# A change to a kernel

A Trainium2 kernel in raw Bass. Each change is traced through the code before it is run; then its result is given, and at the end why.

## The inputs

From the reference program:

~~~python
kernel_name = 'mk_seq_postln_d2_jaxref_r8_e1a34d'
~~~

The reference program's inputs, by name, type and shape:

~~~text
L0_attn_x: float32 [2, 512, 256]
L0_attn_Wq: float32 [256, 256]
L0_attn_Wk: float32 [256, 256]
L0_attn_Wv: float32 [256, 256]
L0_attn_Wo: float32 [256, 256]
L0_ffn_SU_ug: float32 [256]
L0_ffn_SU_dp: float32 [1024]
L0_ffn_Wscale_ug: float32 [2048]
L0_ffn_Wscale_dp: float32 [256]
L0_ffn_W_up: float32 [1024, 256]
L0_ffn_W_gate: float32 [1024, 256]
L0_ffn_W_down: float32 [256, 1024]
L1_attn_w_qkv: float32 [3072, 256]
L1_attn_w_out: float32 [256, 2048]
L1_attn_q_norm_w: float32 [64]
L1_attn_k_norm_w: float32 [64]
L1_ffn_w_gate: float32 [1024, 256]
L1_ffn_w_up: float32 [1024, 256]
L1_ffn_w_down: float32 [256, 1024]
~~~

## The kernel

This version passes the check below. Parts that the changes do not touch are left out, as marked.

~~~python
from contextlib import ExitStack
import numpy as np
import concourse.bass as bass
from concourse import mybir
ALU = mybir.AluOpType
ACT = mybir.ActivationFunctionType
AX = mybir.AxisListType
F32 = mybir.dt.float32
F32R = mybir.dt.float32r
BF16 = mybir.dt.bfloat16
P = 128
B, T, C = 2, 512, 256
KB = C // P
TT = T // P
LN_EPS = 1e-5
H0, HD0 = 16, 16
HG = 4
NHG = H0 // HG
ATTN_THRESHOLD, ATTN_EPS = -0.1, 1e-6
W0_AT = [0, 512, 896, 1152]
W0_COLS = 1280
PART_BLOCKS = [[0], [1], [2, 3]]
PART_AT = [(W0_AT[kbs[0]], sum(T - kb * P for kb in kbs)) for kbs in PART_BLOCKS]
INTER = 1024
NI = INTER // P
KV, REP, HD1 = 8, 4, 64
WIN = 64
NQ = T // WIN
GW = (REP + 1) * HD1
GV = GW + HD1
GN = GW + HD1
RMS_EPS = 1e-6
MASKED = -1e30
NIT = B * KV
TENSOR_PASS = [("turn1q", 4, 1), ("out1", 6, 0), ("turn_p", 5, 0), ("turn1q", 4, 0), ("turn1k", 4), ("proj1", 1, 0),
    ("proj1", 1, 1), ("turn_p", 5, 2), ("turn_p", 5, 1), ("scores1", 4, 0), ("pv1", 5, 0), ("scores1", 4, 1),
    ("proj1", 1, 2), ("turn_p", 5, 3), ("proj1", 1, 3), ("out1", 6, 1), ("pv1", 5, 1)]
SCALAR_PASS = [("turn1q", 4, 1), ("squares", 2), ("turn1k", 4), ("turn1q", 4, 0), ("turn_p", 5, 0), ("turn_p", 5, 1),
    ("proj1", 1, 1), ("turn_p", 5, 2), ("proj1", 1, 0), ("exps", 4, 0), ("pv1", 5, 0), ("exps", 4, 1), ("proj1", 1,
    2), ("wout", 5), ("turn_p", 5, 3), ("proj1", 1, 3), ("exps", 4, 2), ("exps", 4, 3), ("pv1", 5, 1)]
VECTOR_PASS = [("turn1q", 4, 1), ("values1", 2), ("turn1k", 4), ("turn1q", 4, 0), ("rope_sums", 3), ("probs", 5, 3),
    ("maxima", 4, 0), ("maxima", 4, 1), ("square_sums", 2), ("normed", 3), ("pv1", 5, 0), ("maxima", 4, 2), ("maxima",
    4, 3), ("probs", 4, 0), ("probs", 4, 1), ("cosines", 2), ("probs", 4, 2), ("pv1", 5, 1)]
GPSIMD_PASS = [("rms_inverses", 3), ("sines", 2), ("wout", 5)]
PASSES = NIT + max(step[1] for step in TENSOR_PASS + SCALAR_PASS + VECTOR_PASS + GPSIMD_PASS)
OUT_BEHIND = max(step[1] for step in TENSOR_PASS if step[0] == "out1")
EARLY_AT = [NI + 5, NI + 6, NI + 7]
EARLY = len(EARLY_AT)
SLOTS = 3
FLAG = 2
RING = 6
FFN1_CHUNKS = [("ug1", c) for c in range(4)] + [("down1", c) for c in range(2)]
WOUT_FIRST = NIT + 1 - next(step[1] for step in SCALAR_PASS if step[0] == "wout")
CHUNKS = ([("x", 0, "split", "dve"), ("w0", 0, "split", "dve"), ("sel", 0, "copy", "dve"),
           ("sel", 1, "copy", "dve"), ("w0", 1, "split", "dve"), ("x", 1, "split", "dve"),
           ("had", 0, "copy", "dve"), ("down0", 0, "tree", "dve"), ("down0", 1, "tree", "dve")]
          + [("ug0", c, "pair", "dve") for c in range(4)]
          + [("msk", 0, "copy", "dve"), ("eye", 0, "copy", "dve")]
          + [("qkv", g, "split", "pool") for g in range(KV)]
          + [("wout", i, "split", "pool") for i in range(WOUT_FIRST)]
          + [ch + ("split", "pool") for i in range(len(FFN1_CHUNKS))
             for ch in [FFN1_CHUNKS[i]] + [("wout", WOUT_FIRST + i)] * (WOUT_FIRST + i < NIT)])
LOADS = [k for k, ch in enumerate(CHUNKS) if ch[2] != "tree"]
CHUNK_NO = {(name, c): k for k, (name, c, _, _) in enumerate(CHUNKS)}
CHUNK_COLS = {"x": 1024, "w0": 1024, "sel": 1024, "had": P, "down0": 1024, "ug0": 1024, "msk": 1024, "eye": P,
              "qkv": KB * GV, "wout": 512, "ug1": 1024, "down1": 1024}
def counted(k, wanted):
    return sum(1 for ch in CHUNKS[:k + 1] if wanted(ch))
def has(i):
    return 0 <= i < NIT
def program_steps():
    s = [("chunk", ("x", 0)), ("chunk", ("w0", 0)), ("chunk", ("sel", 0)), ("chunk", ("sel", 1)), ("qk0", 0),
         ("chunk", ("w0", 1)), ("stack0", 0, 0), ("v0", 0), ("tree",), ("chunk", ("x", 1)), ("chunk", ("had", 0))]
    for n in range(B * NHG + 1):
        now, last, then = divmod(n, NHG), divmod(n - 1, NHG), divmod(n + 1, NHG)
        if n == 1:
            s.append(("chunk", ("down0", 0)))
        if 2 <= n <= 5:
            s.append(("pair", n - 2))
        for part in range(3):
            if n < B * NHG:
                s.append(("scores0",) + now + (part,))
            if n and part < 2:
                s.append(("pv0",) + last + (part,))
            if n == 1 and part == 0:
                s.append(("prep_down", 0))
        if n == 1:
            s.append(("chunk", ("down0", 1)))
        if 2 <= n <= 5:
            s.append(("chunk", ("ug0", n - 2)))
        if n + 1 < B * NHG:
            if n + 1 == NHG:
# ... lines 93 to 144 left out
STEPS = program_steps()
def post_ln_two_layers(nc, dram, out):
    with ExitStack() as ctx:
        def sem(name):
            return ctx.enter_context(nc.semaphore(name))
        def place(scope, name, shape, dt=F32):
            return scope.enter_context(nc.sbuf_tensor(name, [P] + shape, dt))
        def keep(name, shape, dt=F32):
            return place(ctx, name, shape, dt)
# ... lines 154 to 178 left out
        ri0 = keep("row_inverse0", [TT, HG])
        with ExitStack() as s:
            ug0h = place(s, "ug0_high", [4, 1024], F32R)
            ug0l = place(s, "ug0_low", [4, 1024], F32R)
            dn0h = place(s, "down0_high", [2, 1024], F32R)
            dn0l = place(s, "down0_low", [2, 1024], F32R)
            end_a = nc.sbuf_base
        with ExitStack() as s:
            place(s, "below_tree", [4096], F32)
            tree = place(s, "down_tree", [2, NI, C], F32)
        with ExitStack() as s:
            qn = place(s, "roped", [TT, GN], F32)
            wol = place(s, "wout_low", [2, 2, C], F32R)
            qth = place(s, "q_t_high", [2, NQ, 2, WIN], F32R)
            qtl = place(s, "q_t_low", [2, NQ, 2, WIN], F32R)
            kth = place(s, "k_t_high", [2, T], F32R)
            ktl = place(s, "k_t_low", [2, T], F32R)
            pr = place(s, "probs", [4, 4, P], F32)
            end_b = nc.sbuf_base
        hold_a = keep("place_a", [(max(end_a, end_b) - nc.sbuf_base + 3) // 4])
        with ExitStack() as s:
            wt = place(s, "weights_t", [2, HG, W0_COLS], F32)
            sel = place(s, "selectors", [2, 1024], F32R)
            end_a = nc.sbuf_base
        with ExitStack() as s:
            qkvh = place(s, "qkv_high", [KV, KB * GV], F32R)
            qkvl = place(s, "qkv_low", [KV, KB * GV], F32R)
            end_b = nc.sbuf_base
        with ExitStack() as s:
# ... lines 208 to 230 left out
            pl = place(s, "prep_low", [1024], F32R)
        with ExitStack() as s:
            v1 = place(s, "v1_rows", [5, 2, TT, HD1], F32)
            rot1 = place(s, "rope_cos_part", [TT, GW], F32)
            ssq = place(s, "square_sums", [TT * (REP + 1)], F32)
            rr = place(s, "rms_inverse", [2, TT * (REP + 1)], F32)
            negm = place(s, "minus_max", [4, 4], F32)
            psum1 = place(s, "prob_sums", [4, 4], F32)
            pinv = place(s, "prob_inverse", [4, 4], F32)
            place(s, "until_w0_ends", [(w0_end - nc.sbuf_base) // 4])
            ffn0_at = nc.sbuf_base
            prt = place(s, "probs_t", [4, 512], F32)
            ah = place(s, "out1_t_high", [2, T], F32R)
            al = place(s, "out1_t_low", [2, T], F32R)
            woh = place(s, "wout_high", [2, 2, C], F32R)
            ffn1_at = nc.sbuf_base
            qraw = place(s, "qkv_rows", [2, TT, GV], F32)
            rot2 = place(s, "rope_sin_part", [TT, GW], F32)
            sq = place(s, "squares", [TT, GW], F32)
            cos5 = place(s, "cos_weighted", [TT, GW], F32)
            sin5 = place(s, "sin_weighted", [TT, GW], F32)
        with ExitStack() as s:
            place(s, "below_tables", [(ffn1_at - base_c) // 4])
            ctab = place(s, "cos_sin_table", [2, TT, HD1], F32)
            nw = place(s, "norm_weights", [2, GW], F32)
        ffn_buffers = []
        for layer, at in ((0, ffn0_at), (1, ffn1_at)):
# ... lines 258 to 262 left out
        ps = ctx.enter_context(nc.psum_tensor("psum", [P, 8, 512], F32))
# ... lines 264 to 266 left out
        ch_hi = sem("chunk_high")
        ch_lo = {"dve": sem("chunk_low_dve"), "pool": sem("chunk_low_pool")}
        const_in = {name: sem("in_" + name) for name in
                    ("identity", "sign_ug", "sign_dp", "scale_ug", "scale_dp")}
# ... lines 271 to 274 left out
        tables_in = sem("tables_in")
# ... lines 276 to 284 left out
        xn_done = sem("x_rows_ready")
        hi_done = sem("high_of_bank")
        w_mask = sem("weights0_masked")
        tree_done = sem("tree_done")
        dn_hi = sem("down0_high_done")
        dn_lo = sem("down0_low_done")
        hh_done, hl_done = sem("hidden_high_done"), sem("hidden_low_done")
# ... lines 292 to 294 left out
        qn_done = sem("roped_done")
        v1_done = sem("v1_done")
        mx_done = [sem(f"minus_max_done{c}") for c in range(TT)]
        pr_done = [sem(f"probs_done{c}") for c in range(TT)]
        job = {}
        fills = [0] * 8
        ring_at = [0]
        def chunk_wait(eng, key):
            k = CHUNK_NO[key]
            kind, low = CHUNKS[k][2:]
            if kind != "copy":
                eng.wait_ge(ch_hi, counted(k, lambda c: c[2] != "copy"))
            eng.wait_ge(ch_lo[low], counted(k, lambda c: c[3] == low))
        def emptied(eng, *keys):
            for key in keys:
                bank, n = job[key]
                eng.wait_ge(emptied_[bank], n + 1)
        after_out = {}
        unmarked = []
        hi_no = {}
        block = ctx.enter_context(nc.Block())
        @block.tensor
        def _(pe):
            def claim(key, bank=None):
                if bank is None:
                    bank = ring_at[0] % RING
                    ring_at[0] += 1
                job[key] = (bank, fills[bank])
                if fills[bank]:
                    pe.wait_ge(emptied_[bank], fills[bank])
                fills[bank] += 1
                for out in unmarked:
                    after_out[out] = key
                unmarked.clear()
                return ps[:, bank, :], full[bank]
            def three(o, a, b_, first, last, **kw):
                (ah_, al_), (bh_, bl_) = a, b_
                nc.tensor.matmul(o, ah_, bh_, start=first, stop=False, **kw)
                nc.tensor.matmul(o, ah_, bl_, start=False, stop=False, **kw)
                return nc.tensor.matmul(o, al_, bh_, start=False, stop=last, **kw)
            acc = {}
            def x_ready(layer, b):
                if layer == 0:
                    chunk_wait(pe, ("x", b))
                else:
                    emptied(pe, *[("xt", layer, b, kb) for kb in range(KB)])
            def qk0(b):
                x_ready(0, b)
                chunk_wait(pe, ("w0", 0))
                for z in range(2):
                    for m in range(KB):
                        o, done = claim(("qk0", b, z, m))
                        for kb in range(KB):
                            at = z * C + m * P
                            mm = three(o, (w0h[:, 0, kb, at:at + P], w0l[:, 0, kb, at:at + P]),
                                       (xh[:, b, kb, :], xl[:, b, kb, :]), kb == 0, kb == KB - 1)
                        mm.then_inc(done, 1)
            def v0(b):
                chunk_wait(pe, ("w0", 1))
                for half_ in range(2):
                    o, done = claim(("v0", b, half_))
                    for t2 in range(2):
                        t = 2 * half_ + t2
                        for kb in range(KB):
                            mm = three(o[:, t2 * C:(t2 + 1) * C],
                                       (xh[:, b, kb, t * P:(t + 1) * P], xl[:, b, kb, t * P:(t + 1) * P]),
                                       (w0h[:, 1, kb, 0:C], w0l[:, 1, kb, 0:C]), kb == 0, kb == KB - 1)
                    mm.then_inc(done, 1)
            def stack0(b, hg):
                chunk_wait(pe, ("sel", 1))
                for z in range(2):
                    emptied(pe, ("qk0", b, z, hg // 2))
                    for j2 in range(2):
                        j = (2 * hg + j2) % 4
                        o, done = claim(("stack0", b, hg, z, j2))
                        sv = sel[:].rearrange("p z (j l m) -> p z j l m", j=4, l=2)
                        nc.tensor.matmul(o, sv[:, z, j, 0, :], qkh[:, z, hg // 2, :], start=True, stop=False)
                        nc.tensor.matmul(o, sv[:, z, j, 1, :], qkl[:, z, hg // 2, :], start=False,
                                         stop=True).then_inc(done, 1)
            def scores0(b, hg, part):
                if part == 0:
# ... lines 376 to 402 left out
            def turn0(b, hg):
                emptied(pe, ("pv0", b, hg))
                pe.wait_ge(const_in["identity"], 16)
                o, done = claim(("turn0", b, hg), 7)
                for t in range(TT):
                    mm = nc.tensor.transpose(o[:, t * P:(t + 1) * P], osb[:, t * P:(t + 1) * P], ident[:])
                mm.then_inc(done, 1)
            def at0(b):
                emptied(pe, *[("turn0", b, hg) for hg in range(NHG)])
                for kb in range(KB):
                    o, done = claim(("at0", b, kb))
                    for t in range(TT):
                        mm = nc.tensor.transpose(o[:, t * P:(t + 1) * P], an[:, t, kb * P:(kb + 1) * P], ident[:])
                    mm.then_inc(done, 1)
            def wo0(b):
                emptied(pe, *[("at0", b, kb) for kb in range(KB)])
                for half_ in range(2):
                    o, done = claim(("y", 0, b, half_))
                    for t2 in range(2):
                        t = 2 * half_ + t2
                        for kb in range(KB):
                            mm = three(o[:, t2 * C:(t2 + 1) * C],
                                       (ath[:, kb, t * P:(t + 1) * P], atl[:, kb, t * P:(t + 1) * P]),
                                       (w0h[:, 1, kb, C:2 * C], w0l[:, 1, kb, C:2 * C]), kb == 0, kb == KB - 1)
                    mm.then_inc(done, 1)
            def xt(layer, b):
                pe.wait_ge(xn_done, (layer - 1) * B + b + 1)
                for kb in range(KB):
                    o, done = claim(("xt", layer, b, kb))
                    for t in range(TT):
                        mm = nc.tensor.transpose(o[:, t * P:(t + 1) * P], xn[:, b * TT + t, kb * P:(kb + 1) * P],
                                                 ident[:])
                    mm.then_inc(done, 1)
            def prep_ug(c):
                chunk_wait(pe, ("ug0", c))
                for m in range(KB):
                    o, done = claim(("prep_ug", c, m))
                    nc.tensor.matmul(o, had[:], ph[:, m * 512:(m + 1) * 512], start=True, stop=False)
                    nc.tensor.matmul(o, had[:], pl[:, m * 512:(m + 1) * 512], start=False, stop=True).then_inc(done, 1)
            def prep_down(c):
                chunk_wait(pe, ("had", 0))
                chunk_wait(pe, ("down0", c))
                for m in range(2):
                    o, done = claim(("prep_down", c, m))
                    nc.tensor.matmul(o, had[:], ph[:, m * 512:(m + 1) * 512], start=True, stop=False)
                    nc.tensor.matmul(o, had[:], pl[:, m * 512:(m + 1) * 512], start=False,
                                     stop=True).then_inc(done, 1)
            def ffn(layer, n):
                sg, hf, hh, hl = ffn_buffers[layer]
# ... lines 452 to 487 left out
            def proj1(k, t):
# ... lines 489 to 498 left out
                mm.then_inc(done, 1)
            def turn1k(k):
                pe.wait_ge(qn_done, k + 1)
                o, done = claim(("turn1k", k))
                for t in range(TT):
                    mm = nc.tensor.transpose(o[:, t * P:(t + 1) * P], qn[:, t, REP * HD1:GN], ident[:])
                mm.then_inc(done, 1)
            def turn1q(k, hp):
                pe.wait_ge(qn_done, k + 1)
                o, done = claim(("turn1q", k, hp))
                for t in range(TT):
                    mm = nc.tensor.transpose(o[:, t * P:(t + 1) * P], qn[:, t, hp * P:(hp + 1) * P], ident[:])
                mm.then_inc(done, 1)
            def scores1(k, half_):
# ... lines 513 to 520 left out
                for q4 in range(4):
# ... lines 522 to 524 left out
                    for z, (qt, kt) in enumerate(((qth, kth), (qth, ktl), (qtl, kth))):
                        for h2 in range(2):
                            o, done = banks[h2]
                            mm = nc.tensor.matmul(o[:, at:at + k1 - k0], qt[rows[h2], n, qb, :, :].rearrange("p a w -> p (a w)"),
                                                  kt[rows[h2], n, k0:k1], start=False, stop=z == 2,
                                                  skip_group_check=True)
                            if q4 == 3 and z == 2:
                                mm.then_inc(done, 1)
            def turn_p(k, c):
                pe.wait_ge(pr_done[c], k + 1)
                o, done = claim(("turn1p", k, c))
                for q in range(4):
                    mm = nc.tensor.transpose(o[:, q * P:(q + 1) * P], pr[:, c, q, :], ident[:])
                mm.then_inc(done, 1)
            def pv1(k, half_):
                if half_ == 0:
                    pe.wait_ge(v1_done, k + 1)
                o, done = claim(("pv1", k, half_))
                emptied(pe, ("turn1p", k, 2 * half_), ("turn1p", k, 2 * half_ + 1))
                for q4 in range(4):
                    for h2 in range(2):
                        cols = slice(q4 * P, (q4 + 1) * P)
                        mm = nc.tensor.matmul(o[64 * h2:64 * h2 + 64, cols],
                                              v1[:, k % 5, 1 - q4 % 2, 2 * half_ + q4 // 2, :],
                                              prt[:, 2 * half_ + h2, cols], start=True, stop=True)
                mm.then_inc(done, 1)
            acc1 = {}
            def out1(k, half_):
                b, g = divmod(k, KV)
                if g == 0:
                    acc1[half_] = claim(("y", 2, b, half_), 6 + half_)
                if half_ == 0:
                    chunk_wait(pe, ("wout", k))
                emptied(pe, ("pv1", k, half_))
                o, done = acc1[half_]
                for t2 in range(2):
                    t = 2 * half_ + t2
                    for hp in range(2):
                        mm = three(o[:, t2 * C:(t2 + 1) * C],
                                   (ah[:, hp, t * P:(t + 1) * P], al[:, hp, t * P:(t + 1) * P]),
                                   (woh[:, k % 2, hp, :], wol[:, k % 2, hp, :]),
                                   g == 0 and hp == 0 and t2 == 0, g == KV - 1 and hp == 1,
                                   skip_group_check=True)
                if g == KV - 1:
                    mm.then_inc(done, 1)
                unmarked.append((k, half_))
            in_pass = dict(proj1=proj1, turn1k=turn1k, turn1q=turn1q, scores1=scores1, turn_p=turn_p, pv1=pv1, out1=out1)
            def attn1(k):
                for step, behind, *part in TENSOR_PASS:
                    if has(k - behind):
                        in_pass[step](k - behind, *part)
            do = dict(qk0=qk0, v0=v0, stack0=stack0, scores0=scores0, pv0=pv0, turn0=turn0, at0=at0, wo0=wo0, xt=xt,
                      prep_ug=prep_ug, prep_down=prep_down, ffn=ffn, attn1=attn1)
            for step, *args in STEPS:
                if step in do:
                    do[step](*args)
        def take(eng, key):
            bank, n = job[key]
            eng.wait_ge(full[bank], n + 1)
            return ps[:, bank, :], emptied_[bank]
        def filled(eng, key):
            bank, n = job[key]
            eng.wait_ge(full[bank], n + 1)
        def rows_free(eng, k):
            if k >= 2:
                for read in (ss_done, cos_done, sin_done, v1_done):
                    eng.wait_ge(read, k - 1)
        def raw_chunk(eng, k):
            n = LOADS.index(k)
            eng.wait_ge(ch_in[n % SLOTS], 16 * (n // SLOTS + 1))
            return raw[:, n % SLOTS, 0:CHUNK_COLS[CHUNKS[k][0]]]
        def chunk_target(name, c):
            if name == "x":
                return [a[:, c].rearrange("p k t -> p (k t)") for a in (xh, xl)]
            if name == "w0":
                return [a[:, c].rearrange("p k t -> p (k t)") for a in (w0h, w0l)]
            if name in ("ug0", "down0"):
                return [ph[:], pl[:]]
            if name == "wout":
                return [a[:, c % 2].rearrange("p k t -> p (k t)") for a in (woh, wol)]
            return [a[:, c, :] for a in {"qkv": (qkvh, qkvl), "ug1": (ug1h, ug1l), "down1": (dn1h, dn1l)}[name]]
        @block.sync
        def _(sp):
            def load_chunk(n):
                k = LOADS[n]
                name, c = CHUNKS[k][:2]
                if n >= SLOTS:
                    chunk_wait(sp, CHUNKS[LOADS[n - SLOTS]][:2])
                sp.dma_start(raw[:, n % SLOTS, 0:CHUNK_COLS[name]],
                             dram[name][:, c % KV if name == "wout" else c, :]).then_inc(ch_in[n % SLOTS], 16)
            def load_const(tile, name):
                sp.dma_start(tile[:], dram[name]).then_inc(const_in[name], 16)
            for n in range(SLOTS):
                load_chunk(n)
            sp.dma_start(tree[:, 0].rearrange("p a b -> p (a b)"),
                         dram["down0"].rearrange("p c n -> p (c n)")).then_inc(tree_in, 16)
            load_chunk(SLOTS)
            for tile, name in ((ident, "identity"), (scale_dp, "scale_dp"), (sign_dp, "sign_dp"),
                               (scale_ug, "scale_ug"), (sign_ug, "sign_ug")):
                load_const(tile, name)
            load_chunk(SLOTS + 1)
            sp.dma_start(xn[:, 0:TT, :], dram["x_rows"][:, 0:TT, :]).then_inc(rows_in[0], 16)
            for n in range(SLOTS + 2, len(LOADS)):
                if CHUNKS[LOADS[n]][0] == "msk":
                    chunk_wait(sp, ("ug0", 3))
                    sp.dma_start(xn[:, TT:, :], dram["x_rows"][:, TT:, :]).then_inc(rows_in[1], 16)
                    filled(sp, ("y", 0, B - 1, 1))
                    sp.dma_start(ctab[:], dram["cos_sin"]).then_inc(tables_in, 16)
                    sp.dma_start(nw[:], dram["norm_w"]).then_inc(tables_in, 16)
                load_chunk(n)
            for b in range(B):
                sp.wait_ge(xn_done, 3 * B + b + 1)
                sp.dma_start(out[:, b * TT:(b + 1) * TT, :], xn[:, b * TT:(b + 1) * TT, :]).then_inc(stored, 16)
            sp.wait_ge(stored, 16 * B)
        @block.scalar
        def _(act):
            def high(key, dst, **scale):
                o, _ = take(act, key)
                hi_no[key] = len(hi_no) + 1
                if scale:
                    nc.scalar.activation(dst, o, ACT.Copy, **scale).then_inc(hi_done, 1)
                else:
                    nc.scalar.copy(dst, o).then_inc(hi_done, 1)
            def chunk(key):
                k = CHUNK_NO[key]
                name, c, kind, low = CHUNKS[k]
                if kind == "copy":
                    return
                if kind == "split":
                    src = raw_chunk(act, k)
                elif kind == "pair":
                    act.wait_ge(pair_done, c + 1)
                    src = pair[:]
                else:
                    act.wait_ge(tree_done, 1)
                    src = tree[:, 1, 4 * c:4 * c + 4, :].rearrange("p a b -> p (a b)")
                nc.scalar.copy(chunk_target(name, c)[0], src).then_inc(ch_hi, 1)
            def qk0(b):
                for z in range(2):
                    for m in range(KB):
                        high(("qk0", b, z, m), qkh[:, z, m, :])
            def v0(b):
                act.wait_ge(vaug_zero, 1)
                for half_ in range(2):
                    o, done = take(act, ("v0", b, half_))
                    nc.scalar.copy(vaug[:, 2 * half_:2 * half_ + 2, :, 0:HD0],
                                   o.rearrange("p (t h d) -> p t h d", t=2, h=H0)).then_inc(done, 1)
            def stack0(b, hg):
                for j2 in range(2):
                    o, done = take(act, ("stack0", b, hg, 0, j2))
                    nc.scalar.copy(stk[:, hg % 2, 0, j2, :], o).then_inc(done, 1)
            def scores0(b, hg, part):
                act.wait_ge(bias_set, 1)
                at, w = PART_AT[part]
                for h4 in (0, 2):
                    o, done = take(act, ("scores0", b, hg, part, h4))
                    nc.scalar.activation(wt[:, hg % 2, h4, at:at + w], o[:, 0:w], ACT.Relu,
                                         bias=bias0[:]).then_inc(done, 1)
            def pv0(b, hg, half_):
                if half_ == 0:
                    return
                o, done = take(act, ("pv0", b, hg))
                n = b * NHG + hg
                if n:
                    filled(act, ("turn0",) + divmod(n - 1, NHG))
                nc.scalar.copy(osb[:], o).then_inc(done, 1)
            def at0(b):
                for kb in range(KB):
                    high(("at0", b, kb), ath[:, kb, :])
            def xt(layer, b):
                for kb in range(KB):
                    high(("xt", layer, b, kb), xh[:, b, kb, :])
            def prep_ug(c):
                act.wait_ge(const_in["sign_ug"], 16)
                for m in range(KB):
                    high(("prep_ug", c, m), ug0h[:, c, m * 512:(m + 1) * 512], scale=sign_ug[:, m:m + 1])
            def prep_down(c):
                for m in range(2):
                    emptied(act, ("prep_down", c, m))
                    nc.scalar.copy(dn0h[:, c, m * 512:(m + 1) * 512], dtmp[:, m, :]).then_inc(dn_hi, 1)
            def ffn(layer, n):
                sg, hf, hh, hl = ffn_buffers[layer]
# ... lines 707 to 712 left out
                if layer == 0:
                    act.wait_ge(scales_set, 1)
                kw = dict(scale=scale_ug[:, NI + i:NI + i + 1]) if layer == 0 else {}
                nc.scalar.activation(sg[:, n % 2, :], o, ACT.Silu, **kw).then_inc(done, 1)
                emptied(act, ("ffn", layer, n, 0))
                nc.scalar.copy(hh[:, n % 3, :], hf[:, n % 2, :]).then_inc(hh_done, 1)
            def proj1(k, t):
                rows_free(act, k)
                o, done = take(act, ("proj1", k, t))
                nc.scalar.copy(qraw[:, k % 2, t, :], o[:, 0:GV]).then_inc(done, 1)
            def squares(k):
                for t in range(TT):
                    emptied(act, ("proj1", k, t))
                if k:
                    act.wait_ge(ss_done, k)
                nc.scalar.activation(sq[:], qraw[:, k % 2, :, 0:GW], ACT.Square).then_inc(sq_done, 1)
            def turn1k(k):
                high(("turn1k", k), kth[:, k % 2, :])
            def turn1q(k, hp):
                o, _ = take(act, ("turn1q", k, hp))
                hi_no["turn1q", k, hp] = len(hi_no) + 1
                nc.scalar.copy(qth[:, k % 2, :, hp, :], o.rearrange("p (qb w) -> p qb w", qb=NQ)).then_inc(hi_done, 1)
            def exps(k, c):
                o, done = take(act, ("scores1", k, c))
                act.wait_ge(mx_done[c], k + 1)
                if k:
                    filled(act, ("turn1p", k - 1, c))
                for q in range(4):
                    e = nc.scalar.activation(pr[:, c, q, :], o[:, q * P:(q + 1) * P], ACT.Exp,
                                             bias=negm[:, c, q:q + 1], accum_out=psum1[:, c, q:q + 1])
                e.then_inc(done, 1)
            def turn_p(k, c):
                o, done = take(act, ("turn1p", k, c))
                if k:
                    filled(act, ("pv1", k - 1, c // 2))
                nc.scalar.copy(prt[:, c, :], o).then_inc(done, 1)
            def pv1(k, half_):
                o, _ = take(act, ("pv1", k, half_))
                hi_no[("pv1", k, half_)] = len(hi_no) + 1
                nc.scalar.copy(ah[:, :, half_ * 256:(half_ + 1) * 256].rearrange("p hp (q w) -> p q hp w", q=4),
                               o.rearrange("p (q hp w) -> p q hp w", q=4, hp=2)).then_inc(hi_done, 1)
            def wout(k):
                if k >= 2:
                    for half_ in range(2):
                        filled(act, after_out[k - 2, half_])
                chunk(("wout", k))
            in_pass = dict(proj1=proj1, turn1k=turn1k, turn1q=turn1q, turn_p=turn_p, pv1=pv1, squares=squares,
                            exps=exps, wout=wout)
            def attn1(k):
                for step, behind, *part in SCALAR_PASS:
                    if has(k - behind):
                        in_pass[step](k - behind, *part)
            do = dict(chunk=chunk, qk0=qk0, v0=v0, stack0=stack0, scores0=scores0, pv0=pv0, at0=at0, xt=xt,
                      prep_ug=prep_ug, prep_down=prep_down, ffn=ffn, attn1=attn1)
            for step, *args in STEPS:
# ... lines 768 to 770 left out
        def _(dve):
            links = [0]
            def link(ins):
                links[0] += 1
                ins.then_inc(vlink, 1)
                dve.wait_ge(vlink, links[0])
            def low(key, dst, hi, o=None):
                o_, done = take(dve, key)
                dve.wait_ge(hi_done, hi_no[key])
                nc.vector.tensor_tensor(dst, o_ if o is None else o(o_), hi.bitcast(F32), ALU.subtract).then_inc(
                    done, 1)
            def chunk(key):
                k = CHUNK_NO[key]
                name, c, kind, lo = CHUNKS[k]
                if lo != "dve":
                    return
                if kind == "tree":
                    dve.wait_ge(tree_done, 1)
                    r = tree[:, 1, 4 * c:4 * c + 4, :].rearrange("p a b -> p (a b)")
                elif kind == "pair":
                    dve.wait_ge(pair_done, c + 1)
                    r = pair[:]
                else:
                    r = raw_chunk(dve, k)
                if kind != "copy":
                    dve.wait_ge(ch_hi, counted(k, lambda x: x[2] != "copy"))
                    hi, dst = chunk_target(name, c)
                    last = nc.vector.tensor_tensor(dst, r, hi.bitcast(F32), ALU.subtract)
                elif name == "sel":
                    last = nc.vector.tensor_copy(sel[:, c, :], r)
                elif name == "had":
                    last = nc.vector.tensor_copy(had[:], r)
                elif name == "eye":
                    last = nc.vector.tensor_copy(eye2[:], r)
                else:
                    last = nc.vector.tensor_copy(wmask[:].rearrange("p a b -> p (a b)"), r)
                last.then_inc(ch_lo["dve"], 1)
            def qk0(b):
                for z in range(2):
                    for m in range(KB):
                        low(("qk0", b, z, m), qkl[:, z, m, :], qkh[:, z, m, :])
            def stack0(b, hg):
                for j2 in range(2):
                    o, done = take(dve, ("stack0", b, hg, 1, j2))
                    nc.vector.tensor_copy(stk[:, hg % 2, 1, j2, :], o).then_inc(done, 1)
            def scores0(b, hg, part):
                at, w = PART_AT[part]
                for h4 in (1, 3):
                    o, done = take(dve, ("scores0", b, hg, part, h4))
                    nc.vector.tensor_scalar(wt[:, hg % 2, h4, at:at + w], o[:, 0:w], -ATTN_THRESHOLD, 0.0,
                                            ALU.add, ALU.max).then_inc(done, 1)
            def turn0(b, hg):
                o, done = take(dve, ("turn0", b, hg))
                ov = o.rearrange("p (t h w) -> p t h w", t=TT, h=HG)
                link(nc.vector.tensor_scalar(rs0[:], ov[:, :, :, HD0], ATTN_EPS, None, ALU.add))
                link(nc.vector.reciprocal(ri0[:], rs0[:]))
                nc.vector.tensor_tensor(
                    an[:, :, 64 * hg:64 * hg + 64].rearrange("p t (h d) -> p t h d", h=HG), ov[:, :, :, 0:HD0],
                    ri0[:].rearrange("p t (h a) -> p t h a", a=1).to_broadcast([P, TT, HG, HD0]),
                    ALU.mult).then_inc(done, 1)
            def at0(b):
                for kb in range(KB):
                    low(("at0", b, kb), atl[:, kb, :], ath[:, kb, :])
            def xt(layer, b):
                for kb in range(KB):
                    low(("xt", layer, b, kb), xl[:, b, kb, :], xh[:, b, kb, :])
# ... lines 837 to 857 left out
            def prep_ug(c):
                dve.wait_ge(const_in["sign_ug"], 16)
                for m in range(KB):
                    key = ("prep_ug", c, m)
                    o, done = take(dve, key)
                    dve.wait_ge(hi_done, hi_no[key])
                    cols = slice(m * 512, (m + 1) * 512)
                    nc.vector.scalar_tensor_tensor(out=ug0l[:, c, cols], in0=o, scalar=sign_ug[:, m:m + 1],
                                                   in1=ug0h[:, c, cols].bitcast(F32), op0=ALU.mult,
                                                   op1=ALU.subtract).then_inc(done, 1)
# ... lines 868 to 905 left out
            def values1(k):
# ... lines 907 to 916 left out
                nc.vector.tensor_copy(v1[64:128, slot, 1, :, :], r[0:64, :, GW:GV]).then_inc(v1_done, 1)
            def cosines(k):
                if k:
                    dve.wait_ge(qn_done, k)
                for t in range(TT):
                    emptied(dve, ("proj1", k, t))
                if k == 0:
                    dve.wait_ge(tabs_done, 1)
                nc.vector.tensor_tensor(rot1[:], qraw[:, k % 2, :, 0:GW], cos5[:], ALU.mult).then_inc(cos_done, 1)
            def square_sums(k):
                dve.wait_ge(sq_done, k + 1)
                if k:
                    dve.wait_ge(rr_done, k)
                nc.vector.tensor_reduce(ssq[:].rearrange("p (t h) -> p t h", t=TT),
                                        sq[:].rearrange("p t (h d) -> p t h d", d=HD1), AX.X, ALU.add).then_inc(
                                            ss_done, 1)
            def rope_sums(k):
                dve.wait_ge(cos_done, k + 1)
                dve.wait_ge(sin_done, k + 1)
                nc.vector.tensor_tensor(rot1[:], rot1[:], rot2[:], ALU.add).then_inc(rope_sum, 1)
            def normed(k):
                dve.wait_ge(rope_sum, k + 1)
                dve.wait_ge(rr_done, k + 1)
                if k == 0:
                    filled(dve, ("y", 1, B - 1, 1))
                if k:
                    filled(dve, ("turn1k", k - 1))
                    for hp in range(2):
                        filled(dve, ("turn1q", k - 1, hp))
                inverse = rr[:, k % 2, :].rearrange("p (t h a) -> p t h a", t=TT, a=1)
                nc.vector.tensor_tensor(
# ... lines 948 to 950 left out
                nc.vector.tensor_tensor(
                    qn[:, :, 0:REP * HD1].rearrange("p t (h d) -> p t h d", d=HD1),
                    rot1[:, :, 0:REP * HD1].rearrange("p t (h d) -> p t h d", d=HD1),
                    inverse[:, :, 0:REP, :].to_broadcast([P, TT, REP, HD1]), ALU.mult).then_inc(qn_done, 1)
            def turn1k(k):
                low(("turn1k", k), ktl[:, k % 2, :], kth[:, k % 2, :])
            def turn1q(k, hp):
                low(("turn1q", k, hp), qtl[:, k % 2, :, hp, :], qth[:, k % 2, :, hp, :],
                    lambda o: o.rearrange("p (qb w) -> p qb w", qb=NQ))
            def probs(k, c):
                emptied(dve, ("scores1", k, c))
                link(nc.vector.reciprocal(pinv[:, c, :], psum1[:, c, :]))
                nc.vector.tensor_tensor(pr[:, c], pr[:, c],
                                        pinv[:, c, :].rearrange("p (q a) -> p q a", a=1).to_broadcast([P, 4, P]),
                                        ALU.mult).then_inc(pr_done[c], 1)
            def maxima(k, c):
                o, done = take(dve, ("scores1", k, c))
                nc.vector.tensor_reduce(negm[:, c, :], o.rearrange("p (q w) -> p q w", q=4), AX.X, ALU.max,
                                        negate=True).then_inc(mx_done[c], 1)
            def pv1(k, half_):
                cols = slice(half_ * 256, (half_ + 1) * 256)
                low(("pv1", k, half_), al[:, :, cols].rearrange("p hp (q w) -> p q hp w", q=4),
                    ah[:, :, cols].rearrange("p hp (q w) -> p q hp w", q=4),
                    lambda o: o.rearrange("p (q hp w) -> p q hp w", q=4, hp=2))
            in_pass = dict(turn1k=turn1k, turn1q=turn1q, pv1=pv1, maxima=maxima, probs=probs, cosines=cosines,
                           square_sums=square_sums, normed=normed, values1=values1, rope_sums=rope_sums)
            def attn1(k):
                for step, behind, *part in VECTOR_PASS:
                    if has(k - behind):
                        in_pass[step](k - behind, *part)
            do = dict(chunk=chunk, qk0=qk0, stack0=stack0, scores0=scores0, turn0=turn0, at0=at0, xt=xt, ln=ln,
                      prep_ug=prep_ug, prep_down=prep_down, ffn=ffn, rope_tables=rope_tables, attn1=attn1)
            nc.vector.memset(bias0[:], -ATTN_THRESHOLD).then_inc(bias_set, 1)
            nc.vector.memset(vaug[:], 0.0).then_inc(vaug_zero, 1)
            dve.wait_ge(vaug_zero, 1)
            nc.vector.memset(vaug[:, :, :, HD0:HD0 + 1], 1.0).then_inc(vaug_set, 1)
            def tree_step():
                for name in ("scale_ug", "scale_dp"):
                    dve.wait_ge(const_in[name], 16)
                nc.vector.tensor_scalar(scale_ug[:], scale_ug[:], float(C) ** -0.5, None, ALU.mult)
                nc.vector.tensor_scalar(scale_dp[:], scale_dp[:], float(INTER) ** -0.5, None,
                                        ALU.mult).then_inc(scales_set, 1)
# ... lines 993 to 997 left out
        def _(pool):
            links = [0]
            def link(ins):
                links[0] += 1
                ins.then_inc(plink, 1)
                pool.wait_ge(plink, links[0])
            def tree_step():
                pool.wait_ge(tree_in, 16)
                for n, st in enumerate((4, 2, 1)):
                    a = tree[:, n % 2].rearrange("p (g z s) c -> p g z (s c)", z=2, s=st)
                    o = tree[:, 1 - n % 2].rearrange("p (g z s) c -> p g z (s c)", z=2, s=st)
                    nc.gpsimd.tensor_tensor(o[:, :, 0, :], a[:, :, 0, :], a[:, :, 1, :], ALU.add)
                    last = nc.gpsimd.tensor_tensor(o[:, :, 1, :], a[:, :, 0, :], a[:, :, 1, :], ALU.subtract)
                    if st > 1:
                        link(last)
                last.then_inc(tree_done, 1)
            def pair_step(c):
                if c:
                    chunk_wait(pool, ("ug0", c - 1))
                else:
                    pool.wait_ge(dn_lo, 4)
                r = raw_chunk(pool, CHUNK_NO["ug0", c])
                nc.gpsimd.tensor_tensor(pair[:, 0:512], r[:, 0:512], r[:, 512:1024], ALU.add)
                nc.gpsimd.tensor_tensor(pair[:, 512:1024], r[:, 0:512], r[:, 512:1024], ALU.subtract).then_inc(
                    pair_done, 1)
            def chunk(key):
                k = CHUNK_NO[key]
                name, c, kind, lo = CHUNKS[k]
                if lo != "pool":
                    return
                hi, dst = chunk_target(name, c)
                r = raw_chunk(pool, k)
                pool.wait_ge(ch_hi, counted(k, lambda x: x[2] != "copy"))
                nc.gpsimd.tensor_tensor(dst, r, hi.bitcast(F32), ALU.subtract).then_inc(ch_lo["pool"], 1)
            def scores0(b, hg, part):
                emptied(pool, *[("scores0", b, hg, part, h4) for h4 in range(HG)])
                for kb in PART_BLOCKS[part]:
                    w = wt[:, hg % 2, :, W0_AT[kb]:W0_AT[kb] + P]
                    nc.gpsimd.affine_select(w, w, pattern=[[0, HG], [1, P]], compare_op=ALU.is_ge, fill=0.0, base=0,
                                            channel_multiplier=-1).then_inc(w_mask, 1)
            def prep_down(c):
                for m in range(2):
                    cols = slice(m * 512, (m + 1) * 512)
                    pool.wait_ge(dn_hi, 2 * c + m + 1)
                    nc.gpsimd.tensor_tensor(dn0l[:, c, cols], dtmp[:, m, :], dn0h[:, c, cols].bitcast(F32),
                                            ALU.subtract).then_inc(dn_lo, 1)
            def ln(layer, b):
                pool.wait_ge(ln_var, layer * B + b + 1)
                link(nc.gpsimd.tensor_scalar(var_eps[:], mv[:, :, 1], LN_EPS, None, ALU.add))
                nc.gpsimd.tensor_tensor(rstd[:], var_eps[:], half[:, 0:TT], ALU.pow).then_inc(ln_rstd, 1)
            def sines(k):
                for t in range(TT):
                    emptied(pool, ("proj1", k, t))
                if k:
                    pool.wait_ge(rope_sum, k)
                else:
                    pool.wait_ge(tabs_done, 1)
                rv = qraw[:, k % 2, :, 0:GW].rearrange("p t (h z d) -> p t h z d", h=REP + 1, z=2)
                sv = sin5[:].rearrange("p t (h z d) -> p t h z d", h=REP + 1, z=2)
                ov = rot2[:].rearrange("p t (h z d) -> p t h z d", h=REP + 1, z=2)
                for z in range(2):
                    last = nc.gpsimd.tensor_tensor(ov[:, :, :, z, :], rv[:, :, :, 1 - z, :], sv[:, :, :, z, :], ALU.mult)
                last.then_inc(sin_done, 1)
            def rms_inverses(k):
                pool.wait_ge(ss_done, k + 1)
                if k >= 2:
                    pool.wait_ge(qn_done, k - 1)
                r = rr[:, k % 2, :]
                link(nc.gpsimd.tensor_scalar(r, ssq[:], 1.0 / HD1, RMS_EPS, ALU.mult, ALU.add))
                nc.gpsimd.tensor_tensor(r, r, half[:], ALU.pow).then_inc(rr_done, 1)
            def wout(k):
                chunk(("wout", k))
            in_pass = dict(sines=sines, rms_inverses=rms_inverses, wout=wout)
            def attn1(k):
                for step, behind, *part in GPSIMD_PASS:
                    if has(k - behind):
                        in_pass[step](k - behind, *part)
            do = dict(tree=tree_step, pair=pair_step, chunk=chunk, scores0=scores0, prep_down=prep_down, ln=ln, attn1=attn1)
            nc.gpsimd.memset(half[:], -0.5).then_inc(half_set, 1)
            pool.wait_ge(half_set, 1)
            for step, *args in STEPS:
                if step in do:
                    do[step](*args)
def constants():
    f = np.float32
# ... lines 1083 to 1085 left out
    for j in range(4):
        for par in range(2):
            for copy in range(4):
                for i in range(HD0):
                    row, col = HD0 * (2 * j + par) + i, 64 * par + HD0 * copy + i
                    sel[row, 0, j, copy % 2, col] = 1.0
                    sel[row, 1, j, copy // 2, col] = float(HD0) ** -0.5
    q, j = np.arange(WIN)[:, None], np.arange(P)[None, :]
    near = (j > q) & (j <= q + WIN)
# ... lines 1095 to 1097 left out
    msk[:, 0] = np.tile(np.concatenate([first] + [plain] * 7, axis=1), (2, 1))
    eye = np.zeros((P, 1, P), f)
    eye[:, 0] = np.tile(np.eye(WIN, dtype=f), (2, 2))
# ... lines 1101 to 1113 left out
def kernel(L0_attn_x, L0_attn_Wq, L0_attn_Wk, L0_attn_Wv, L0_attn_Wo, L0_ffn_SU_ug, L0_ffn_SU_dp, L0_ffn_Wscale_ug,
# ... lines 1115 to 1119 left out
    def k_rows(w):
        w = a(w).T
        return w.reshape(w.shape[0] // P, P, w.shape[1]).transpose(1, 0, 2)
    def up_gate(up, gate):
        w = np.stack([k_rows(up), k_rows(gate)], axis=2)
        w = w.reshape(P, KB, 2, 4, 2, P).transpose(0, 3, 1, 4, 2, 5)
        return w.reshape(P, 4, 1024)
# ... lines 1127 to 1156 left out
    for name, v in arrays.items():
        v = np.ascontiguousarray(v)
        feed["in_" + name] = v
        dram[name] = nc.dram_tensor("in_" + name, v.shape, mybir.dt.from_np(v.dtype), kind="ExternalInput").ap()
    out = nc.dram_tensor("out", (B, T, C), F32, kind="ExternalOutput").ap()
# ... lines 1162 to 1165 left out
~~~

## The check

Each version is built for the chip and then run in the instruction-level simulator with its race detector on. The run must end, and the outputs must be finite and agree with the reference within bounds. A version can fail by a data race, a semaphore race, a deadlock, NaN or inf, wrong values, a read of memory that it has not written, or a refusal by the build. The simulator fills memory that was never written with NaN and refuses most reads of bytes that still belong to an earlier tile.

## Change 1, to the kernel above

~~~diff
--- before.py
+++ after.py
@@ -39,9 +39,9 @@
     ("proj1", 1, 1), ("turn_p", 5, 2), ("proj1", 1, 0), ("exps", 4, 0), ("pv1", 5, 0), ("exps", 4, 1), ("proj1", 1,
     2), ("wout", 5), ("turn_p", 5, 3), ("proj1", 1, 3), ("exps", 4, 2), ("exps", 4, 3), ("pv1", 5, 1)]
 VECTOR_PASS = [("turn1q", 4, 1), ("values1", 2), ("turn1k", 4), ("turn1q", 4, 0), ("rope_sums", 3), ("probs", 5, 3),
-    ("maxima", 4, 0), ("maxima", 4, 1), ("square_sums", 2), ("normed", 3), ("pv1", 5, 0), ("maxima", 4, 2), ("maxima",
-    4, 3), ("probs", 4, 0), ("probs", 4, 1), ("cosines", 2), ("probs", 4, 2), ("pv1", 5, 1)]
-GPSIMD_PASS = [("rms_inverses", 3), ("sines", 2), ("wout", 5)]
+    ("maxima", 4, 0), ("maxima", 4, 1), ("square_sums", 2), ("normed", 3), ("maxima", 4, 2), ("maxima",
+    4, 3), ("probs", 4, 0), ("probs", 4, 1), ("cosines", 2), ("probs", 4, 2)]
+GPSIMD_PASS = [("rms_inverses", 3), ("sines", 2)]
 PASSES = NIT + max(step[1] for step in TENSOR_PASS + SCALAR_PASS + VECTOR_PASS + GPSIMD_PASS)
 OUT_BEHIND = max(step[1] for step in TENSOR_PASS if step[0] == "out1")
 EARLY_AT = [NI + 5, NI + 6, NI + 7]
@@ -57,9 +57,9 @@
           + [("ug0", c, "pair", "dve") for c in range(4)]
           + [("msk", 0, "copy", "dve"), ("eye", 0, "copy", "dve")]
           + [("qkv", g, "split", "pool") for g in range(KV)]
-          + [("wout", i, "split", "pool") for i in range(WOUT_FIRST)]
-          + [ch + ("split", "pool") for i in range(len(FFN1_CHUNKS))
-             for ch in [FFN1_CHUNKS[i]] + [("wout", WOUT_FIRST + i)] * (WOUT_FIRST + i < NIT)])
+          + [("wout", i, "single", "pool") for i in range(WOUT_FIRST)]
+          + [ch for i in range(len(FFN1_CHUNKS))
+             for ch in [FFN1_CHUNKS[i] + ("split", "pool")] + [("wout", WOUT_FIRST + i, "single", "pool")] * (WOUT_FIRST + i < NIT)])
 LOADS = [k for k, ch in enumerate(CHUNKS) if ch[2] != "tree"]
 CHUNK_NO = {(name, c): k for k, (name, c, _, _) in enumerate(CHUNKS)}
 CHUNK_COLS = {"x": 1024, "w0": 1024, "sel": 1024, "had": P, "down0": 1024, "ug0": 1024, "msk": 1024, "eye": P,
@@ -188,7 +188,6 @@
             tree = place(s, "down_tree", [2, NI, C], F32)
         with ExitStack() as s:
             qn = place(s, "roped", [TT, GN], F32)
-            wol = place(s, "wout_low", [2, 2, C], F32R)
             qth = place(s, "q_t_high", [2, NQ, 2, WIN], F32R)
             qtl = place(s, "q_t_low", [2, NQ, 2, WIN], F32R)
             kth = place(s, "k_t_high", [2, T], F32R)
@@ -240,9 +239,9 @@
             place(s, "until_w0_ends", [(w0_end - nc.sbuf_base) // 4])
             ffn0_at = nc.sbuf_base
             prt = place(s, "probs_t", [4, 512], F32)
-            ah = place(s, "out1_t_high", [2, T], F32R)
-            al = place(s, "out1_t_low", [2, T], F32R)
-            woh = place(s, "wout_high", [2, 2, C], F32R)
+            place(s, "below_out1", [2, T], F32)
+            a1 = place(s, "out1_t", [2, T], F32)
+            wo1 = place(s, "wout_t", [2, 2, C], F32)
             ffn1_at = nc.sbuf_base
             qraw = place(s, "qkv_rows", [2, TT, GV], F32)
             rot2 = place(s, "rope_sin_part", [TT, GW], F32)
@@ -304,7 +303,8 @@
             kind, low = CHUNKS[k][2:]
             if kind != "copy":
                 eng.wait_ge(ch_hi, counted(k, lambda c: c[2] != "copy"))
-            eng.wait_ge(ch_lo[low], counted(k, lambda c: c[3] == low))
+            if kind != "single":
+                eng.wait_ge(ch_lo[low], counted(k, lambda c: c[3] == low and c[2] != "single"))
         def emptied(eng, *keys):
             for key in keys:
                 bank, n = job[key]
@@ -560,11 +560,9 @@
                 for t2 in range(2):
                     t = 2 * half_ + t2
                     for hp in range(2):
-                        mm = three(o[:, t2 * C:(t2 + 1) * C],
-                                   (ah[:, hp, t * P:(t + 1) * P], al[:, hp, t * P:(t + 1) * P]),
-                                   (woh[:, k % 2, hp, :], wol[:, k % 2, hp, :]),
-                                   g == 0 and hp == 0 and t2 == 0, g == KV - 1 and hp == 1,
-                                   skip_group_check=True)
+                        mm = nc.tensor.matmul(o[:, t2 * C:(t2 + 1) * C], a1[:, hp, t * P:(t + 1) * P], wo1[:, k % 2, hp, :],
+                                              start=g == 0 and hp == 0 and t2 == 0, stop=g == KV - 1 and hp == 1,
+                                              skip_group_check=True)
                 if g == KV - 1:
                     mm.then_inc(done, 1)
                 unmarked.append((k, half_))
@@ -601,7 +599,7 @@
             if name in ("ug0", "down0"):
                 return [ph[:], pl[:]]
             if name == "wout":
-                return [a[:, c % 2].rearrange("p k t -> p (k t)") for a in (woh, wol)]
+                return [wo1[:, c % 2].rearrange("p k t -> p (k t)")]
             return [a[:, c, :] for a in {"qkv": (qkvh, qkvl), "ug1": (ug1h, ug1l), "down1": (dn1h, dn1l)}[name]]
         @block.sync
         def _(sp):
@@ -650,7 +648,7 @@
                 name, c, kind, low = CHUNKS[k]
                 if kind == "copy":
                     return
-                if kind == "split":
+                if kind in ("split", "single"):
                     src = raw_chunk(act, k)
                 elif kind == "pair":
                     act.wait_ge(pair_done, c + 1)
@@ -747,10 +745,9 @@
                     filled(act, ("pv1", k - 1, c // 2))
                 nc.scalar.copy(prt[:, c, :], o).then_inc(done, 1)
             def pv1(k, half_):
-                o, _ = take(act, ("pv1", k, half_))
-                hi_no[("pv1", k, half_)] = len(hi_no) + 1
-                nc.scalar.copy(ah[:, :, half_ * 256:(half_ + 1) * 256].rearrange("p hp (q w) -> p q hp w", q=4),
-                               o.rearrange("p (q hp w) -> p q hp w", q=4, hp=2)).then_inc(hi_done, 1)
+                o, done = take(act, ("pv1", k, half_))
+                nc.scalar.copy(a1[:, :, half_ * 256:(half_ + 1) * 256].rearrange("p hp (q w) -> p q hp w", q=4),
+                               o.rearrange("p (q hp w) -> p q hp w", q=4, hp=2)).then_inc(done, 1)
             def wout(k):
                 if k >= 2:
                     for half_ in range(2):
@@ -967,12 +964,7 @@
                 o, done = take(dve, ("scores1", k, c))
                 nc.vector.tensor_reduce(negm[:, c, :], o.rearrange("p (q w) -> p q w", q=4), AX.X, ALU.max,
                                         negate=True).then_inc(mx_done[c], 1)
-            def pv1(k, half_):
-                cols = slice(half_ * 256, (half_ + 1) * 256)
-                low(("pv1", k, half_), al[:, :, cols].rearrange("p hp (q w) -> p q hp w", q=4),
-                    ah[:, :, cols].rearrange("p hp (q w) -> p q hp w", q=4),
-                    lambda o: o.rearrange("p (q hp w) -> p q hp w", q=4, hp=2))
-            in_pass = dict(turn1k=turn1k, turn1q=turn1q, pv1=pv1, maxima=maxima, probs=probs, cosines=cosines,
+            in_pass = dict(turn1k=turn1k, turn1q=turn1q, maxima=maxima, probs=probs, cosines=cosines,
                            square_sums=square_sums, normed=normed, values1=values1, rope_sums=rope_sums)
             def attn1(k):
                 for step, behind, *part in VECTOR_PASS:
@@ -1023,7 +1015,7 @@
             def chunk(key):
                 k = CHUNK_NO[key]
                 name, c, kind, lo = CHUNKS[k]
-                if lo != "pool":
+                if lo != "pool" or kind == "single":
                     return
                 hi, dst = chunk_target(name, c)
                 r = raw_chunk(pool, k)
@@ -1065,9 +1057,7 @@
                 r = rr[:, k % 2, :]
                 link(nc.gpsimd.tensor_scalar(r, ssq[:], 1.0 / HD1, RMS_EPS, ALU.mult, ALU.add))
                 nc.gpsimd.tensor_tensor(r, r, half[:], ALU.pow).then_inc(rr_done, 1)
-            def wout(k):
-                chunk(("wout", k))
-            in_pass = dict(sines=sines, rms_inverses=rms_inverses, wout=wout)
+            in_pass = dict(sines=sines, rms_inverses=rms_inverses)
             def attn1(k):
                 for step, behind, *part in GPSIMD_PASS:
                     if has(k - behind):
~~~

### Trace

**Step 1. The diff, hunk by hunk.**
- Pass lists: both `pv1` entries leave `VECTOR_PASS`; `("wout", 5)` leaves `GPSIMD_PASS`.
- `CHUNKS`: the 16 `wout` chunks become kind `"single"`; the others keep their kinds.
- Place A: `wol` goes, and `qth`, `qtl`, `kth`, `ktl`, `pr` slide down.
- Place C: `ah, al, woh` become filler `below_out1`, `a1`, `wo1` (F32).
- `chunk_wait`: singles wait on `ch_hi` only; `ch_lo` counts exclude singles.
- PE `out1`: one F32 matmul replaces `three`.
- `chunk_target("wout")` returns one view; scalar `chunk` accepts `"single"`.
- Scalar `pv1` writes `a1`, increments `done` (emptied), and takes no `hi_no`.
- Vector `pv1` goes; GpSimd `chunk` skips singles, and its `wout` goes.

**Step 2. Tuple shapes and constants.** `NIT` = 16 and the scalar `wout` stays at 5, so `WOUT_FIRST` = 12. The tail list yields `FFN1_CHUNKS[i] + ("split", "pool")` and 4-tuples for wout 12..15; i = 4, 5 give an empty product. Every entry has four fields, in the old order. `PASSES` still takes its maximum from `out1` at 6.

**Step 3. Do the chunk counts still match their increments?** `ch_hi` is counted over `c[2] != "copy"`, which includes singles. Scalar `chunk` passes `if kind in ("split", "single")` and ends `.then_inc(ch_hi, 1)`, once per wout. For `ch_lo["pool"]`, GpSimd increments for 8 qkv chunks, then 6 ffn1 chunks. The new count gives 1..8 for qkv, 9 for `("ug1", 0)` and 14 for the last. Wout no longer runs on GpSimd, since `("wout", 5)` left `GPSIMD_PASS`; `or kind == "single"` would return early too. No wait expects a missing increment.

**Step 4. Can SP overwrite a raw slot too soon?** `load_chunk(n)` waits for load n-3. If n-3 is a wout, its sole reader is now the scalar copy, whose completion is the `ch_hi` increment. If it is ug1, both counts are awaited. The following `ch_in[n % SLOTS]` increment comes only after the reader saw the previous DMA's full 16, so two DMAs never fill one count together, which the Trainium skill's DMA page warns about. Closed.

**Step 5. Place A bytes.** The layer-0 side is ug0h 0..16384, ug0l ..32768, dn0h ..40960, dn0l ..49152. The new other side is qn 0..6144, qth ..14336, qtl ..22528, kth ..26624, ktl ..30720, pr ..38912. `max(end_a, end_b)` stays at 49152, so `hold_a` and everything above keep their addresses.

Does `pr`, now over ug0l's tail and dn0h, get written while layer 0 reads these? `normed(0)` waits `filled(dve, ("y", 1, B - 1, 1))`; only then do `qn_done`, the turns, the scores and `exps` follow. The scalar writes to qth, kth and pr wait for `full` of later PE work. PE matmuls complete in program order, so layer 0's reads are over. The tree at 16384..32768 was consumed earlier, before dn0 was formed. Closed by the `filled` line.

**Step 6. Place C bytes.** From `ffn0_at`: prt 8192, filler 4096, a1 4096, wo1 4096, giving `ffn1_at` at +20480. Formerly the last three were also 4096 each, so `ffn1_at` is unmoved. `a1` stands where `al` was and `wo1` where `woh` was. Is an ffn0 buffer below still live at the first write? `a1` is first written in pass 5 after `take(act, ("pv1", 0, 0))`; `wout(0)` follows it in `SCALAR_PASS`. Both come behind the layer-0 PE reads through the `normed(0)` chain, whatever the exact split of the ffn buffers, whose lines are left out.

**Step 7. Who writes what `out1` reads?** `a1[:, :, half_*256:...]` is written by scalar `pv1`, with columns matching t = 2*half_+t2. The copy increments `done`, which is `emptied_[bank]`, and `out1` has `emptied(pe, ("pv1", k, half_))`. `wo1[:, k % 2]` is written by the scalar chunk, and `chunk_wait(pe, ("wout", k))` at half 0 waits on its `ch_hi` count; half 1 follows on the PE. Both tiles are complete before any read.

**Step 8. Overwrites of `a1` and `wo1`.** In pass i, PE runs `out1(i-6, 0)` second and `pv1(i-5, 0)` later; `out1(i-6, 1)` directly precedes `pv1(i-5, 1)`. So `full` of `pv1(k, half_)` implies `out1(k-1, half_)` has finished. Pass 6: out1(0,0), then pv1(1,0). Pass 20: out1(14,1), then pv1(15,1). For `wo1`, `wout(k)` waits `filled(act, after_out[k - 2, half_])`; for k = 2 in pass 7, `after_out[0, 1]` is `("pv1", 1, 1)` of pass 6, already issued. This gives order without a cycle.

**Step 9. Bank accounting.** Each `pv1` fill formerly got one emptied increment from the vector `low`; now it gets one from the scalar copy. The next `claim` waits `fills[bank]`, and the only reader of that bank is the scalar copy. `hi_no` loses the pv1 keys together with the `hi_done` increments, so `len(hi_no) + 1` still numbers the increments in scalar order. No vector `low` looks up a pv1 key.

**Step 10. Waits lost with the vector `pv1`.** The removed `take` showed the vector engine that PE had finished `pv1(k)`. Does `values1` need that for `v1` slot k % 5? `values1(k)` runs in pass k+2; the old slot's reader `pv1(k-5)` is in pass k. The vector pass starts with `turn1q(·, 1)`, which takes `full` of PE's first step in pass k+2, later than both earlier passes' pv1. Even slot k-4, read in pass k+1, is covered. For k = 15, pass 17, turn1q(13,1) exists. The middle of `values1` is left out and not needed.

`maxima(k, c)` rewrites `negm`, which `exps(k-1, c)` reads; `probs(k-1, c)` waited emptied scores1 earlier on the vector queue (c = 3 through `("probs", 5, 3)` before it). `probs` and `exps` are tied by `pr_done` and `filled(turn1p)`. Closed.

**Step 11. Waits lost on GpSimd.** Its wout waited on `ch_in` and a `ch_hi` count. The later ug1/down1 writes wait for a larger `ch_hi` count, thus for all prior scalar copies, so any overlay protection through wout persists. `sines` and `rms_inverses` carry their own `rope_sum`, `ss_done` and `qn_done` waits.

**Step 12. The F32 matmul.** The stationary is [128,128] F32 and the moving operand [128,256] F32, both in SBUF; the output is 256 fp32 columns of one bank. `pv1` also multiplies F32 tiles. `start` is true only for g = 0, hp = 0, t2 = 0: it clears the whole bank's bits, so t2 = 1's first product overwrites and the rest add, as the Trainium skill's PSUM page describes. Banks 6 and 7 hold one half each. The full product replaces high·high + high·low + low·high, so precision does not drop. The scalar copies keep F32, so no rounding enters.

**Step 13. Forecast.** No fault was found. Left-out lines could still name `ah`, `al` or `wol`, but every printed use is replaced. The riskiest new access is PE reading `a1` after a single scalar write, closed by `emptied(pe, ("pv1", k, half_))` with the scalar `.then_inc(done, 1)`; next is the moved `pr`, closed by the `normed(0)` wait. The version should pass.

Verdict before the run: it passes the check (chance of passing: 92 in 100).

### Result

The version passed the check. It also gave the right result on a Trainium2 chip.

## Why change 1 passed

A near version failed with a data race:

~~~text
RaceCondition: Single-core race (core 0)
WRITE(hidden_low0) without proper synchronization with prior op WRITE(cos_sin_table) that updates tables_in to 16, but this WRITE only waited on tables_in >= 0. The prior op is SDMA packets on HWDGE queue of SP (qSPDynamicHW) engines 0,1,2,3,4,5,6,7,8,9,10,11,12,13,14,15 (#19 on engine 0).
Prior Instruction I-4745 :  SP DMACopy wait:S[bank1_full]>=28 out=[dt.float32@cos_sin_table_set:[[512, 128], [1, 512]]] in=[dt.float32@in_cos_sin_set:[[512, 128], [1, 512]]] queue=qSPDynamicHW mode=Copy oob_is_err=True cce_op=AluOpType.bypass single_packet=False ant_dge_precooked=True  update:S[tables_in]+=16
[cut]
~~~

From that version to this one:

~~~diff
--- before.py
+++ after.py
@@ -240,4 +240,5 @@
             ffn0_at = nc.sbuf_base
             prt = place(s, "probs_t", [4, 512], F32)
+            place(s, "below_out1", [2, T], F32)
             a1 = place(s, "out1_t", [2, T], F32)
             wo1 = place(s, "wout_t", [2, 2, C], F32)
~~~

The easiest place to break is an address that the diff never names. `ctab` is laid above `place(s, "below_tables", [(ffn1_at - base_c) // 4])`, so it starts at `ffn1_at`. The last wait before its DMA is `filled(sp, ("y", 0, B - 1, 1))`, the attention output of layer 0, while the layer-0 feed-forward steps still have hidden tiles to write. Nothing orders the write that the message names against the table load, so the two must not share bytes.

The old block above `ffn0_at` held `prt` 8192, `ah` 4096, `al` 4096 and `woh` 4096 bytes: 20480. The change drops one tile, and `place(s, "below_out1", [2, T], F32)` puts its 4096 bytes back, so `ffn1_at` stays at +20480.

The near version lacks only that line. There `ffn1_at` falls to +16384 and `ctab` covers +16384..18432. The message names the pair: a write of `hidden_low0` after the write of `cos_sin_table`, having waited only on `tables_in >= 0`. The layer-0 buffer shapes are left out; the message shows that one reaches past +16384. The deciding rule comes from code and message: overlaid tiles need an order between their accesses, such as a wait, or disjoint bytes. Here the filler gives disjoint bytes.

The trace in hindsight. The forecast was right. Step 6 decided it, by adding up 20480 and finding `ffn1_at` unmoved; but it asked only about `a1` and `wo1`, never about `ctab`, whose early load makes that address matter. Step 5 is false in "consumed earlier, before dn0 was formed": the program puts `("prep_down", 0)` before `("chunk", ("down0", 1))`, so the second half of the tree's result is read after the first part of `dn0h` is due. What keeps them apart is that the tree ends at 32768, where `dn0h` begins. For `a1` and `wo1`, step 6 rested on order and needed no feed-forward shapes, and step 10 rested on the vector queue order, not on the unprinted middle of `values1`. The pass settles, for the check and for the one chip result, the doubt about left-out uses of the old names.

To carry over. When a change removes a tile from a hand-laid overlay, recompute every base taken after it, and check what else starts there, such as a table loaded by an early DMA, against the tiles still live below.
